# A change to a kernel

A Trainium2 kernel in raw Bass. Each change is traced through the code before it is run; then its result is given, and at the end why.

## The inputs

From the reference program:

~~~python
kernel_name = 'mk_sandwich_d2_jaxref_r8_4b14be'
~~~

The reference program's inputs, by name, type and shape:

~~~text
L0_attn_seq: float32 [2, 2048, 128]
L0_attn_norm_w: float32 [128]
L0_attn_w_qkv: float32 [128, 3072]
L0_attn_pm_k: float32 [16, 16, 64]
L0_attn_pm_v: float32 [16, 16, 64]
L0_attn_w_out: float32 [1024, 128]
L0_attn_b_out: float32 [128]
L0_ffn_g1: float32 [128]
L0_ffn_g2: float32 [128]
L0_ffn_Wq: float32 [128, 128]
L0_ffn_Wkc: float32 [32, 128]
L0_ffn_Wvc: float32 [32, 128]
L0_ffn_Wo: float32 [128, 128]
L0_ffn_Wr: float32 [8, 128]
L0_ffn_expert_bias: float32 [8]
L0_ffn_sW1: float32 [128, 128]
L0_ffn_sW2: float32 [128, 128]
L0_ffn_sW3: float32 [128, 128]
L0_ffn_eW1: float32 [8, 128, 128]
L0_ffn_eW2: float32 [8, 128, 128]
L0_ffn_eW3: float32 [8, 128, 128]
L1_attn_Wq: float32 [2, 128, 128]
L1_attn_Wk: float32 [128, 128]
L1_attn_Wv: float32 [128, 128]
L1_attn_Wo: float32 [128, 256]
L1_ffn_router_W: float32 [128, 8]
L1_ffn_router_b: float32 [8]
L1_ffn_ln_g: float32 [8, 128]
L1_ffn_ln_b: float32 [8, 128]
L1_ffn_W1: float32 [8, 128, 512]
L1_ffn_b1: float32 [8, 512]
L1_ffn_W2: float32 [8, 512, 128]
L1_ffn_b2: float32 [8, 128]
~~~

## The kernel

This version passes the check below. Parts that the changes do not touch are left out, as marked.

~~~python
import numpy as np
import concourse.bass as bass
import concourse.mybir as mybir
from contextlib import ExitStack
F32 = mybir.dt.float32
F32R = mybir.dt.float32r
BF16 = mybir.dt.bfloat16
U32 = mybir.dt.uint32
ALU = mybir.AluOpType
ACT = mybir.ActivationFunctionType
AXX = mybir.AxisListType.X
P = 128
D = 128
BATCH = 2
SEQ = 2048
TILES = BATCH * SEQ // P
BT = SEQ // P
BLK = 512
BPT = BLK // P
# ... lines 20 to 67 left out
def local_attention(nc, dr, X, g):
    m = Mem(nc, "a_")
    with m:
# ... lines 71 to 238 left out
        def place(n, s, i):
# ... lines 240 to 261 left out
        with nc.Block() as block:
# ... lines 263 to 411 left out
            def _(act):
# ... lines 413 to 421 left out
                def evacuate(a, s, *fills):
                    for i in fills:
                        F = (a * ST + s) * FILLS + i
# ... lines 425 to 464 left out
            def _(pe):
# ... lines 466 to 515 left out
                def fill(a, s, *fills):
                    T = a * ST + s
                    for i in fills:
# ... lines 519 to 524 left out
                        if kind == "pt":
                            for k in range(4 if q < 4 else 2):
                                part = pb[:, s, 4 * q + k, :] if q < 4 else ppm[:, s, k * P:(k + 1) * P]
# ... lines 528 to 646 left out
DK = D // HB
# ... lines 648 to 651 left out
NE = 8
# ... lines 653 to 660 left out
def mqa_attention(nc, dr, X, g, S, wq, wkv, ao):
    m = Mem(nc, "b1_")
    with m:
# ... lines 664 to 737 left out
        with nc.Block() as block:
            @block.vector
            def _(dve):
# ... lines 741 to 784 left out
                def q_low(V):
                    for hp in range(2):
                        dst = qs[V % 3][2 * DK:3 * DK, 2 * hp:2 * hp + 2, :]
# ... lines 788 to 795 left out
                def top(V):
# ... lines 797 to 819 left out
                for b in range(BATCH):
                    load(b)
                    V = b * UNITS
# ... lines 823 to 915 left out
            def _(pe):
# ... lines 917 to 1024 left out
                for b in range(BATCH):
                    load(b)
                    V = b * UNITS
# ... lines 1028 to 1067 left out
FIN_LAG = 15
POW_PART = 4
APPLY0 = (6, 7)
def ffn_mixture(nc, dr, X, g, S, w, ao):
    m = Mem(nc, "b2_")
    with m:
# ... lines 1074 to 1077 left out
        lg = m.sb("lg", [P, TILES, NE])
        gate = m.sb("gate", [P, TILES, NE])
        with Mem(nc, "b2a_") as t:
# ... lines 1081 to 1090 left out
            copied = t.sem("copied")
# ... lines 1092 to 1107 left out
            l_done = t.sem("l_done")
# ... lines 1109 to 1219 left out
        F = FinishNorm(m, by_rows=True)
# ... lines 1221 to 1238 left out
        NX = NE + 1
# ... lines 1240 to 1249 left out
        with nc.Block() as block:
# ... lines 1251 to 1314 left out
            def _(dve):
# ... lines 1316 to 1341 left out
                for t in range(ITEMS + FIN_LAG + APPLY0[-1] + 1):
# ... lines 1343 to 1346 left out
                    n, part = divmod(t - FIN_LAG, NX)
# ... lines 1348 to 1396 left out
class FinishNorm:
# ... lines 1398 to 1426 left out
    def row_stats(self, nc, dve, n, s, acc):
        o = n * self.N
        nc.vector.bn_stats(self.st[:, s, :], acc[:, s, :]).then_inc(self.step, 1)
        wait_alone(dve, self.step, o + 2 * s + 1, self.passed)
        nc.vector.bn_aggr(self.mv[:, s, :], self.st[:, s, :]).then_inc(self.step, 1)
        if s == BPT - 1:
            dve.wait_ge(self.step, o + 2 * BPT)
            nc.vector.tensor_scalar(self.ve[:, :], self.mv[:, :, 1], 1e-5, None, ALU.add).then_inc(self.step, 1)
    def applied(self, n, s):
        return (n * BPT + s + 1) * 2
    def apply(self, nc, dve, n, s, acc, X, tile):
        dve.wait_ge(self.powed, n + 1)
        nc.vector.tensor_scalar(acc[:, s, :], acc[:, s, :], self.mv[:, s, 0:1], self.rs[:, s:s + 1],
                                ALU.subtract, ALU.mult).then_inc(self.added, 1)
        dve.wait_ge(self.added, self.applied(n, s) - 1)
        xs = X[:, bass.ds(tile, 1), :]
        nc.vector.tensor_tensor(xs, xs, acc[:, s, None, :], ALU.add).then_inc(self.added, 1)
# ... lines 1444 to 1446 left out
class Router:
    def __init__(self, m, g, lg, gate, softmax_first):
        T = TILES
        self.g, self.lg, self.gate, self.first = g, lg, gate, softmax_first
        self.pr = m.sb("r_pr", [P, T, NE])
        self.mx = m.sb("r_mx", [P, T])
        self.top = m.sb("r_top", [P, T, 8])
        self.idx = m.sb("r_idx", [P, T, 8], U32)
        self.idf = m.sb("r_idf", [P, T, 2])
        self.df = m.sb("r_df", [P, T])
        self.ex = m.sb("r_ex", [P, T])
        self.wt = m.sb("r_wt", [P, 2, T])
        self.oh = m.sb("r_oh", [P, T, NE])
# ... lines 1460 to 1470 left out
    def vector(self, nc, dve):
        T, step, exps, iota = TILES, self.step, self.exps, self.g["iota"]
        lg, gate, pr, mx, top, idx, idf, df, ex, wt, oh = (
# ... lines 1474 to 1503 left out
        for k, dst in ((0, gate), (1, oh)):
# ... lines 1505 to 1511 left out
def ffn_layer0(nc, dr, X, g):
    with Mem(nc, "b_") as m:
# ... lines 1514 to 1519 left out
        with Mem(nc, "b0_") as t:
# ... lines 1521 to 1534 left out
            def flat(x, pat):
                a = x[:, :] if pat is None else x[tuple([slice(None)] * len(x.shape))].rearrange(pat)
                return a
            with nc.Block() as block:
                @block.sync
                def _(sp):
                    for dst, src in ((rq[:, :], "b_wq"), (rkv[:, :], "b_wkv"), (rr[:, :], "b_wr"), (r13[:, :], "b_w13"),
                                     (g12[:, :], "b_g12"), (r2[:, :, :], "b_w2"), (w["wo"][:, :], "b_wo"),
                                     (w["ebias"][:, :], "b_ebias"), (g["iota"][:, :], "iota")):
                        sp.dma_start(dst, dr[src]).then_inc(w_in, 16)
                    sp.wait_ge(w_in, 16 * 9)
                @block.vector
                def _(dve):
                    def weights():
# ... lines 1549 to 1552 left out
                        for k, (raw, dst, pat, _) in enumerate(sets):
                            dve.wait_ge(hi, k + 1)
                            nc.vector.tensor_tensor(flat(dst[1], pat), raw[:, :], flat(dst[0], pat).bitcast(F32),
                                                    ALU.subtract).then_inc(lo, 1)
                    stats_vector(nc, dve, X, S, 1e-6, weights)
                @block.gpsimd
                def _(pool):
                    stats_pool(nc, pool, S, rows=slice(1, 2))
                    pool.wait_ge(hi2, 1)
                    nc.gpsimd.tensor_tensor(w["w2"][1][:, :, :], r2[:, :, :], w["w2"][0][:, :, :].bitcast(F32),
                                            ALU.subtract).then_inc(lo, 1)
                @block.scalar
                def _(act):
                    act.wait_ge(w_in, 16 * 9)
                    nc.scalar.activation(w["w2"][0][:, :, :], r2[:, :, :], ACT.Copy).then_inc(hi2, 1)
                    for k, (raw, dst, pat, _) in enumerate(sets):
                        act.wait_ge(scaled, k + 1)
                        nc.scalar.activation(flat(dst[0], pat), raw[:, :], ACT.Copy).then_inc(hi, 1)
        mqa_attention(nc, dr, X, g, S, wq, wkv, ao)
# ... lines 1572 to 1579 stand in the diff
        wh = m.sb("wh", [P, NW, D], F32R)
        wl = m.sb("wl", [P, NW, D], F32R)
        wv = m.sb("wv", [P, D])
        wo = m.sb("wo", [P, HC, D])
        mask = m.sb("mask", [P, P], BF16)
        room = W.room
# ... lines 1586 to 1591 left out
        with Mem(nc, "c0_") as t:
# ... lines 1593 to 1599 left out
            with nc.Block() as block:
                @block.sync
                def _(sp):
                    sp.dma_start(raw[:, 0::2, :], dr["c_wkq"]).then_inc(w_in, 16)
                    for dst, src in ((wv[:, :], "c_wv"), (wo[:, :, :], "c_wo"), (mask[:, :], "mask1"),
                                     (cs[:, :, :, :], "cs1")):
                        sp.dma_start(dst, dr[src]).then_inc(c_in, 16)
                    sp.wait_ge(c_in, 16 * 4)
                @block.vector
                def _(dve):
                    def weights():
                        dve.wait_ge(w_in, 16)
                        for k in range(0, NW, 2):
                            src = raw[:, k, :].rearrange("p (n two) -> p n two", two=2)
                            dst = raw[:, k + 1, :].rearrange("p (n two) -> p n two", two=2)
                            nc.vector.tensor_scalar(dst[:, :, 0], src[:, :, 1], -1.0, None, ALU.mult).then_inc(rot, 1)
                            nc.vector.tensor_copy(dst[:, :, 1], src[:, :, 0]).then_inc(rot, 1)
                        dve.wait_ge(hi, 1)
                        nc.vector.tensor_tensor(wl[:, :, :], raw[:, :, :], wh[:, :, :].bitcast(F32),
                                                ALU.subtract).then_inc(lo, 1)
                    stats_vector(nc, dve, X, S, 1e-5, weights)
                @block.gpsimd
                def _(pool):
                    W.zero(nc)
                    LF.zero(nc)
                    stats_pool(nc, pool, S, rows=slice(0, 1))
# ... lines 1626 to 1645 left out
        F = FinishNorm(m, by_rows=True)
# ... lines 1647 to 1690 left out
        lg_b, tot_b, rank_b = misc[:, 3 * P:4 * P], misc[:, 0:SIZES[0] * NE], misc[:, 256:256 + SIZES[0] * NE]
        BACK = BATCH - 1
        with nc.Block() as block:
            @block.sync
            def _(sp):
                W.tables(sp, dr)
# ... lines 1697 to 1699 left out
                sp.wait_ge(rope_hi, BATCH * NR)
                sp.wait_ge(rope_lo, BATCH * NR)
                W.weights(sp, dr)
                W.wait(sp)
# ... lines 1704 to 1736 stand in the diff
                        dve.wait_ge(xt_mm, n - 1)
                    for s in range(BPT):
                        tile = bass.ds(n * BPT + s, 1)
                        nc.vector.tensor_scalar(xn[:, i % 2, s, :], X[:, tile, :], S.mean[:, tile, 0], S.r[:, tile],
                                                ALU.subtract, ALU.mult).then_inc(xn_ready, 1)
                def low(b, i):
                    dve.wait_ge(x_copied, (b * BB + i) * 2 + 2)
                    nc.vector.tensor_tensor(xl[:, i % 2, :], tb[:, i % 2, :], xh[:, i % 2, :].bitcast(F32),
                                            ALU.subtract).then_inc(xl_ready, 1)
# ... lines 1746 to 1751 left out
                def rope_low(b, q):
                    dve.wait_ge(rope_hi, b * NR + q + 1)
                    cols = slice(q // R * BLK, (q // R + 1) * BLK)
                    nc.vector.tensor_tensor(kql[:, q % R, cols], rp[:, q % 2, :], kqh[:, q % R, cols].bitcast(F32),
                                            ALU.subtract).then_inc(rope_lo, 1)
                def load(b):
# ... lines 1758 to 1760 left out
                    for i in range(BB):
# ... lines 1762 to 1765 left out
                            norm(b, i + 2)
                        rope(b, R * i + 1)
                        rope_low(b, R * i)
                        if i + 1 < BB:
# ... lines 1770 to 1775 stand in the diff
                    dve.wait_ge(s_mm, G + 1)
                    nc.vector.tensor_reduce(mp[:, u % 2, c:c + 1], sb4[:, (first[u] + c) % 4, 0:tiles_of(u, c) * P],
                                            AXX, ALU.max).then_inc(s_max, 1)
                def bias(b, u):
                    U = b * NU + u
                    dve.wait_ge(s_max, b * NC + first[u + 1])
                    nc.vector.tensor_reduce(mm[:, u % 2:u % 2 + 1], mp[:, u % 2, 0:chunks[u]], AXX,
# ... lines 1783 to 1786 left out
                def output(b, u):
# ... lines 1788 to 1790 left out
                    nc.vector.tensor_reduce(den[:, w:w + 1], ps[:, w, 0:chunks[u]], AXX, ALU.add).then_inc(den_step, 1)
# ... lines 1792 to 1796 left out
                def row_done(b, r):
# ... lines 1798 to 1802 left out
                    dve.wait_ge(y_copied, b * KT + r + 1)
                    F.row_stats(nc, dve, n, s, acc)
                def apply(b, r):
# ... lines 1806 to 1812 stand in the diff
                LF.start(nc, dve)
                for b in range(BATCH):
                    load(b)
# ... lines 1816 to 1818 left out
                    for u in range(NU):
                        for c, ahead, complete in steps_of(u):
                            if c < chunks[u]:
                                G = b * NC + first[u] + c
                                dve.wait_ge(pt_mm, G + 1)
                                if first[u] + c >= 2:
                                    dve.wait_ge(pv_mm, G - 1)
                                wd = tiles_of(u, c) * P
                                gi = (first[u] + c) % 2
                                nc.vector.tensor_copy(pt[:, gi, 0:wd], tb[:, gi, 0:wd]).then_inc(pt_copied, 1)
                            for a in ahead:
                                chunk_max(b, u + 1, a)
                            if complete:
# ... lines 1832 to 1837 stand in the diff
                    unit_out(b, NU - 1)
                    row_done(b, KT - 1)
                    for s in range(BPT):
                        apply(b, KT - BPT + s)
                    dve.wait_ge(F.added, F.applied(b * BB + BB - 1, BPT - 1))
            @block.gpsimd
            def _(pool):
# ... lines 1845 to 1851 left out
                for b in range(BATCH):
                    load(b)
                    if b == BACK:
                        LF.power(nc, pool, 0)
                        LF.power(nc, pool, 1)
                    for i in range(BB):
                        F.pool(nc, pool, b * BB + i, S)
                        if b == BACK and i == 0:
                            LF.power(nc, pool, 2)
                        if b == BACK and i == 1:
                            pool.wait_ge(W.cleared, 16)
# ... lines 1863 to 1869 stand in the diff
                def front(u):
                    number, late = divmod(u - FRONT_AT - 1, 2)
                    if late == 0 and 0 <= number < len(TURNS):
                        if number > 0:
# ... lines 1874 to 1888 stand in the diff
                    nc.scalar.activation(x32[:, i % 2, :], tb[:, i % 2, :], ACT.Copy).then_inc(x_copied, 1)
                def rope_high(b, q):
                    act.wait_ge(rope_add, b * NR + q + 1)
# ... lines 1892 to 1905 left out
                for b in range(BATCH):
                    load(b)
                    for u in range(NU):
# ... lines 1909 to 1912 left out
                        for c in range(chunks[u]):
# ... lines 1914 to 1917 left out
                            if b == BACK and c == 0:
                                front(u)
                        if b == BACK:
# ... lines 1921 to 1927 left out
            def _(pe):
# ... lines 1929 to 1958 left out
                def scores(b, u, c):
# ... lines 1960 to 1963 left out
                    qs = slice(qt * P, (qt + 1) * P)
                    wd = max(2, tiles_of(u, c)) * P
                    ks = slice(c * BLK, c * BLK + wd)
# ... lines 1967 to 1983 left out
                def values(b, u, c):
# ... lines 1985 to 1989 left out
                    for a in range(nt):
                        last = nc.tensor.matmul(pv[:, 0:D], pt[:, k % 2, a * P:(a + 1) * P], v[:, c * BPT + a, :],
                                                start=(c == 0 and a == 0), stop=(c == chunks[u] - 1 and a == nt - 1))
# ... lines 1993 to 2005 stand in the diff
                    if odd == 0 and 0 <= number < len(TURNS):
                        pe.wait_ge(LF.copied, number + 1)
                    if odd == 0 and number == SECOND_LOGITS:
# ... lines 2009 to 2015 stand in the diff
                    if b == BACK:
                        front_read(2 * r + 2)
                    if r > 0:
# ... lines 2019 to 2028 left out
                for b in range(BATCH):
# ... lines 2030 to 2033 left out
                    for u in range(NU):
# ... lines 2035 to 2047 left out
                        if b == BACK:
# ... lines 2049 to 2053 left out
FC = FF // P
BACK_ROWS = [qt for k in range(BT // 2) for qt in (2 * k, 2 * k + 1, BT - 2 - 2 * k, BT - 1 - 2 * k)][:BT]
ORDER = list(range(BT)) + [BT + qt for qt in BACK_ROWS]
SIZES = (BT + BPT, BT - BPT)
START = (0, SIZES[0])
MOST = SIZES[0]
# ... lines 2060 to 2062 left out
PAD = 16
# ... lines 2064 to 2067 left out
FIRST = (SIZES[0] * P * 2 - NE * (RS - 1) + RS - 1) // RS
EARLY = SIZES[0] * P * 2 // RS + NE - 1
# ... lines 2070 to 2072 left out
WRING = 4
XRING = 13
XLEAD = 4
TRASH = ITEMS * RS
# ... lines 2077 to 2085 stand in the diff
SOON = SIZES[0] // BPT
FSTEPS = 2 * BPT + 1
class LastWeights:
    def __init__(self, m):
# ... lines 2090 to 2098 left out
        self.table = m.sb("table", [P, TABLE])
# ... lines 2100 to 2107 left out
    def tables(self, sp, dr):
        for dst, src in ((self.wr[:, :], "d_wr"), (self.rbias[:, :], "d_rbias"), (self.tri[:, :], "d_tri"), (self.ones[:, :], "d_ones"),
                         (self.table[:, :], "d_table"), (self.ids[:, :, :], "d_ids")):
            sp.dma_start(dst, dr[src]).then_inc(self.tables_in, 16)
        sp.wait_ge(self.blanked, 1)
        sp.dma_start(dr["d_xs"].rearrange("(p r c) d -> p r (c d)", p=P, c=2),
                     self.blank[:, None, :].to_broadcast([P, (BLOCKS + 1) * RS // (2 * P), 2 * RW])).then_inc(self.cleared, 16)
    def weights(self, sp, dr):
        for dst, src in ((self.lng[:, :], "d_lng"), (self.lnb[:, :], "d_lnb"), (self.b1raw[:, :, :], "d_b1"),
                         (self.wt[:, :, 0:FF], "d_w1"), (self.wt[:, :, FF:2 * FF], "d_w2"), (self.wt[:, :, 2 * FF + FC:WW], "d_b2")):
            sp.dma_start(dst, dr[src]).then_inc(self.loaded, 16)
# ... lines 2119 to 2123 left out
T_E = slice(0, NE)
T_CAP = slice(NE, 2 * NE)
T_OVER = slice(2 * NE, 4 * NE)
T_FULL = slice(4 * NE, 6 * NE)
T_ROW = slice(6 * NE, 7 * NE)
T_SEG = slice(7 * NE, 9 * NE)
T_I16 = slice(9 * NE, 11 * NE)
T_SLOT = slice(11 * NE, 11 * NE + ITEMS)
T_AT = slice(11 * NE + ITEMS, 11 * NE + 2 * ITEMS)
T_SPARE = slice(11 * NE + 2 * ITEMS, 11 * NE + 4 * ITEMS)
# ... lines 2134 to 2143 left out
class LastFront:
    def __init__(self, m, X, g, W):
        self.X, self.W, self.g = X, W, g
# ... lines 2147 to 2151 left out
        self.lg = m.sb("lg", [P, MOST, NE])
        self.top = m.sb("top", [P, MOST, 8])
        self.idx = m.sb("idx", [P, MOST, 8], U32)
        self.idf = m.sb("idf", [P, MOST, 2])
        self.df = m.sb("df", [P, MOST])
        self.ex = m.sb("ex", [P, MOST])
        self.den = m.sb("den", [P, MOST])
        self.oh = m.sb("oh", [P, 2, MOST, NE])
        self.ohs = m.sb("ohs", [P, MOST, NE])
        self.pre = m.sb("pre", [P, 2, PAD + MOST, NE])
        self.rank = m.sb("rank", [P, 2, MOST, NE])
        self.place = m.sb("place", [P, 2, MOST, NE])
        self.posf = m.sb("posf", [P, 2, MOST])
        self.posu = m.sb("posu", [P, 2, TILES], U32)
        self.base = m.sb("base", [P, NE])
# ... lines 2167 to 2172 left out
        self.copied = m.sem("copied")
        self.l_mm = m.sem("l_mm")
        self.l_scaled = m.sem("l_scaled")
        self.l_done = m.sem("l_done")
        self.choice = m.sem("choice")
        self.exps = m.sem("exps")
        self.count_mm = m.sem("count_mm")
        self.arr = m.sem("arr")
# ... lines 2181 to 2183 left out
    def row_stats(self, nc, dve, c):
        S = self.S
        for i in range(*CHUNKS[c]):
            nc.vector.bn_stats(S.bst[:, i, :], self.X[:, ORDER[i], :]).then_inc(S.step, 1)
    def variances(self, nc, dve, c):
        S = self.S
        at, n = STEPS_AT[c], CHUNKS[c][1] - CHUNKS[c][0]
        tiles = slice(*CHUNKS[c])
        for i in range(*CHUNKS[c]):
            dve.wait_ge(S.step, at + i - tiles.start + 1)
            nc.vector.bn_aggr(S.mean[:, i, :], S.bst[:, i, :]).then_inc(S.step, 1)
        dve.wait_ge(S.step, at + 2 * n)
        nc.vector.tensor_scalar(S.vt[:, tiles], S.mean[:, tiles, 1], 1e-5, 1e-5, ALU.add, ALU.mult).then_inc(S.step, 1)
        nc.vector.tensor_scalar(S.ve[:, 0, tiles], S.mean[:, tiles, 1], 1e-5, None, ALU.add).then_inc(S.step, 1)
        dve.wait_ge(S.step, at + 2 * n + 2)
        nc.vector.tensor_tensor(S.ve[:, 1, tiles], S.vt[:, tiles], S.mean[:, tiles, 1], ALU.add).then_inc(S.step, 1)
    def power(self, nc, pool, c):
        S = self.S
        n = CHUNKS[c][1] - CHUNKS[c][0]
        tiles = slice(*CHUNKS[c])
# ... lines 2204 to 2206 left out
    def zero(self, nc):
        nc.gpsimd.memset(self.pre[:, :, :, :], 0.0).then_inc(self.zeroed, 1)
    def numbers(self, nc, dve, h):
        dve.wait_ge(self.W.tables_in, 16 * 6)
        nc.vector.tensor_copy(self.xr[h][:, :, :, D], self.W.ids[:, :, START[h]:START[h] + SIZES[h]]).then_inc(self.ids_in, 1)
    def scales(self, nc, dve, part):
        S, inv, nbias = self.S, self.inv, self.nbias
        a, b, powers = PARTS[part]
        tiles = slice(a, b)
# ... lines 2216 to 2219 left out
        dve.wait_ge(self.inv_step, 3 * part + 2)
        nc.vector.tensor_tensor(inv[:, tiles], inv[:, tiles], S.r[:, tiles], ALU.mult).then_inc(self.inv_step, 1)
    def rows_scalar(self, nc, act, h, tiles, k, part):
        act.wait_ge(self.inv_step, 3 * part + 3)
        done = self.rows_done[h] if k == 0 else self.twin
        for i in tiles:
            nc.scalar.activation(self.xr[h][:, k, i - START[h], 0:D], self.X[:, ORDER[i], :], ACT.Identity,
                                 bias=self.nbias[:, i:i + 1], scale=self.S.rr[:, i:i + 1]).then_inc(done, 1)
    def rows_vector(self, nc, dve, h, tiles, powers):
        S = self.S
        dve.wait_ge(S.powed, powers)
        for i in tiles:
            nc.vector.tensor_scalar(self.xr[h][:, 0, i - START[h], 0:D], self.X[:, ORDER[i], :], S.mean[:, i, 0:1], S.rr[:, i:i + 1],
                                    ALU.subtract, ALU.mult).then_inc(self.rows_done[h], 1)
# ... lines 2234 to 2238 left out
    def copy_turned(self, nc, act, number, dst, bank):
        act.wait_ge(self.turned, number + 1)
        nc.scalar.activation(dst, bank, ACT.Copy).then_inc(self.copied, 1)
    def product(self, nc, pe, number, tiles, nt, lg_b):
# ... lines 2243 to 2249 stand in the diff
        n = SIZES[h]
        pe.wait_ge(self.choice, CHOICE_AT[h] + 2 * n + 5)
        ohs = self.ohs[:, 0:n, :].rearrange("p t e -> p (t e)")
        nc.tensor.matmul(tot_b, self.W.ones[:, :], ohs, start=True, stop=True)
        nc.tensor.matmul(rank_b, self.W.tri[:, :], ohs, start=True, stop=True).then_inc(self.count_mm, 1)
    def logits(self, nc, dve, h, a, b, part, products, lg_b):
        lg, inv = self.lg, self.inv
        dve.wait_ge(self.l_mm, products)
        dve.wait_ge(self.inv_step, 3 * part + 3)
        nc.vector.tensor_tensor(lg[:, a - START[h]:b - START[h], :], lg_b[:, 0:(b - a) * NE].rearrange("p (t e) -> p t e", e=NE),
                                inv[:, a:b, None].to_broadcast([P, b - a, NE]), ALU.mult).then_inc(self.l_scaled, 1)
    def biased(self, nc, dve, h, scaled):
# ... lines 2262 to 2285 stand in the diff
        nc.scalar.activation(self.ex[:, 0:n], self.df[:, 0:n], ACT.Exp).then_inc(self.exps, 1)
    def gates(self, nc, dve, h):
        xr, choice, ex = self.xr[h], self.choice, self.ex
        n = SIZES[h]
        o = CHOICE_AT[h] + 2 * n + 5
        dve.wait_ge(self.exps, h + 1)
        nc.vector.tensor_scalar(self.den[:, 0:n], ex[:, 0:n], 1.0, None, ALU.add).then_inc(choice, 1)
        dve.wait_ge(choice, o + 1)
        nc.vector.reciprocal(xr[:, 0, :, D + 1], self.den[:, 0:n]).then_inc(choice, 1)
        dve.wait_ge(choice, o + 2)
        nc.vector.tensor_tensor(xr[:, 1, :, D + 1], ex[:, 0:n], xr[:, 0, :, D + 1], ALU.mult).then_inc(choice, 1)
        dve.wait_ge(choice, o + 3)
        nc.vector.tensor_tensor(xr[:, :, :, D + 2], xr[:, :, :, D + 1],
                                self.inv[:, None, START[h]:START[h] + n].to_broadcast([P, 2, n]), ALU.mult).then_inc(choice, 1)
    def read_counts(self, nc, dve, h, tot_b, rank_b):
        n = SIZES[h]
        dve.wait_ge(self.zeroed, 1)
        dve.wait_ge(self.count_mm, h + 1)
        nc.vector.tensor_copy(self.pre[:, 0, PAD:PAD + n, :], tot_b.rearrange("p (t e) -> p t e", e=NE)).then_inc(self.arr, 1)
# ... lines 2305 to 2333 stand in the diff
                if k > 0:
                    pool.wait_ge(self.twin, i + 1)
                nc.gpsimd.indirect_dma_start(dr["d_xs"], bass.IndirectOffsetOnAxis(ap=self.posu[:, k, i:i + 1], axis=0),
                                             self.xr[h][:, k, i - START[h], :], None).then_inc(self.sent[h], 16)
    def placed(self, pool, h):
        pool.wait_ge(self.ids_in, h + 1)
        pool.wait_ge(self.choice, CHOICE_AT[h + 1])
        pool.wait_ge(self.arr, ARR_AT[h + 1])
def ffn_layer1(nc, dr, X, g, W, F, out):
    with Mem(nc, "d_") as m:
        wt, lng, lnb, table, S, pre = W.wt, W.lng, W.lnb, W.table, F.S, F.pre
        F.xr.append(m.sb("xr1", [P, 2, SIZES[1], RW]))
# ... lines 2346 to 2380 left out
        n1 = SIZES[1] * NE
        lg_b, tot_b, rank_b, bias_b = bk[:, 1, 0:PAD * NE], bk[:, 3, 0:n1], bk[:, 5, 0:n1], bk[:, 7, 0:NE * FC]
# ... lines 2383 to 2413 left out
        with nc.Block() as block:
# ... lines 2415 to 2476 left out
            def _(act):
# ... lines 2478 to 2483 left out
                F.rows_scalar(nc, act, 1, range(START[1], TILES), 1, 3)
# ... lines 2485 to 2528 left out
            @block.gpsimd
            def _(pool):
                nc.gpsimd.memset(cum[:, :, :], 0.0).then_inc(zeroed, 1)
# ... lines 2532 to 2537 stand in the diff
                    pool.wait_ge(fstep, (n + 1) * FSTEPS)
                    nc.gpsimd.tensor_tensor(frs[:, n % 2, :], fve[:, n % 2, :], S.half[:, 0:BPT], ALU.pow).then_inc(fpow, 1)
                for j in range(ITEMS):
# ... lines 2541 to 2551 left out
            def _(dve):
                def expert_bias():
                    dve.wait_ge(b_mm, 1)
                    nc.vector.tensor_tensor(wt[:, :, 2 * FF:2 * FF + FC], bias_b.rearrange("p (e c) -> p e c", c=FC), W.b1raw[:, :, :],
                                            ALU.add).then_inc(b_done, 1)
                def first_slots():
                    e16 = slice(0, NE)
# ... lines 2559 to 2563 left out
                    nc.vector.tensor_tensor(F.base[:, :], total[:, 0, :], table[:, T_CAP], ALU.add).then_inc(tab_a, 1)
                    nc.vector.tensor_tensor(least[:, :, :], total[:, 0, :, None].to_broadcast([P, NE, W2]),
                                            table[:, None, T_FULL].to_broadcast([P, NE, W2]), ALU.is_ge).then_inc(tab_a, 1)
                    nc.vector.tensor_tensor(over[:, :, :], total[:, 0, :, None].to_broadcast([P, NE, W2]),
                                            table[:, None, T_OVER].to_broadcast([P, NE, W2]), ALU.is_gt).then_inc(tab_a, 1)
                    dve.wait_ge(tab_a, 4)
                    nc.vector.tensor_reduce(cum[:, 0, NE:2 * NE], least[:, :, :], AXX, ALU.add).then_inc(tab_a, 1)
                    nc.vector.tensor_reduce(offset[:, NE:2 * NE], over[:, :, :], AXX, ALU.add).then_inc(tab_a, 1)
                    for k in range(3):
                        src, dst = cum[:, k % 2, :], cum[:, 1 - k % 2, :]
                        dve.wait_ge(tab_a, 6 + k)
                        nc.vector.tensor_tensor(dst[:, NE:2 * NE], src[:, NE:2 * NE], src[:, NE - 2 ** k:2 * NE - 2 ** k],
# ... lines 2576 to 2578 left out
                    nc.vector.tensor_tensor(past[:, 0:n, e16], table[:, T_SLOT][:, 0:n, None].to_broadcast([P, n, NE]),
                                            cum[:, 1, None, NE:2 * NE].to_broadcast([P, n, NE]), ALU.is_ge).then_inc(tab_a, 1)
                    nc.vector.scalar_tensor_tensor(value[:, 0, e16], filled, -float(P), table[:, T_ROW], ALU.mult,
                                                   ALU.add).then_inc(tab_a, 1)
                    dve.wait_ge(tab_a, 12)
                    nc.vector.tensor_tensor(offset[:, e16], capped[:, NE:2 * NE], capped[:, NE - 1:2 * NE - 1],
                                            ALU.subtract).then_inc(tab_a, 1)
                    nc.vector.tensor_reduce(which[:, 0:n], past[:, 0:n, e16], AXX, ALU.add).then_inc(tab_a, 1)
                    dve.wait_ge(tab_a, 14)
                    nc.vector.tensor_tensor(pick[:, 0:n, e16], table[:, None, T_E].to_broadcast([P, n, NE]),
                                            which[:, 0:n, None].to_broadcast([P, n, NE]), ALU.is_equal).then_inc(tab_a, 1)
# ... lines 2590 to 2597 left out
                def other_slots():
                    n, w = LATE, 2 * NE
                    new = slice(w, 2 * w)
# ... lines 2601 to 2610 left out
                    for k in range(4):
                        src, dst = seg[:, k % 2, :], seg[:, 1 - k % 2, :]
# ... lines 2613 to 2688 left out
                def apply(n):
                    dve.wait_ge(normed, (n + 1) * BPT)
                    for t in range(0, BPT, 2):
                        at = ORDER[n * BPT + t]
                        pair = X[:, at:at + 2, :].rearrange("p t d -> p (t d)")
                        last = nc.vector.tensor_tensor(pair, pair, fin[:, n % 2, t * D:(t + 2) * D], ALU.add)
                    last.then_inc(applied, 1)
# ... lines 2696 to 2842 left out
def build_program(nc, dr, out):
    with Mem(nc, "g_") as gm:
        X = gm.sb("X", [P, TILES, D])
# ... lines 2846 to 2849 left out
        with Mem(nc, "w_") as wm:
            W = LastWeights(wm)
            F = LastFront(wm, X, g, W)
# ... lines 2853 to 2859 left out
    dr = {k: nc.dram_tensor(k, v.shape, mybir.dt.from_np(v.dtype), kind="ExternalInput").ap()
          for k, v in arrays.items()}
# ... lines 2862 to 2868 left out
~~~

## The check

Each version is built for the chip and then run in the instruction-level simulator with its race detector on. The run must end, and the outputs must be finite and agree with the reference within bounds. A version can fail by a data race, a semaphore race, a deadlock, NaN or inf, wrong values, a read of memory that it has not written, or a refusal by the build. The simulator fills memory that was never written with NaN and refuses most reads of bytes that still belong to an earlier tile. The race detector takes semaphore waits and drains, with what follows from them, as order. Queue order serves between TensorE's matmuls and transposes, except in the row-tile case below; on another engine it does not order a compute instruction's write after an earlier compute instruction's read, whatever the distance. It also counts as data races, when nothing orders them, two engines on one PSUM bank and 32-partition quadrant, reads included; two matmuls from different row tiles of one tiling mode into one bank and quadrant; and two Pool instructions in which different Q7 cores both read or both write the same 16 partitions, the cores being counted from each operand's start partition. A wait on an engine's compute instruction covers its earlier compute instructions. Most reads of SBUF or PSUM bytes last written under another tensor's name are refused, padding included.

## Change 1, to the kernel above

~~~diff
--- before.py
+++ after.py
@@ -1572,8 +1572,8 @@
         ffn_mixture(nc, dr, X, g, S, w, ao)
 HC = 2
 SCALE_C = float(D) ** -0.5
-FRONT_AT = 5
-SEND_FIRST = 8
+FRONT_AT = 3
+SEND_FIRST, SEND_SECOND = 5, 18
 def causal_attention(nc, dr, X, g, W, LF):
     with Mem(nc, "c_") as m:
         NW = 2 * (1 + HC)
@@ -1704,33 +1704,61 @@
             @block.vector
             def _(dve):
                 def front(u):
-                    if u < 2:
-                        LF.row_stats(nc, dve, u)
-                        LF.variances(nc, dve, u)
-                    if u == 3:
+                    if u == 0:
                         LF.scales(nc, dve, 0)
                         LF.numbers(nc, dve, 0)
-                    if u == 13:
+                    if u == 11:
                         LF.row_stats(nc, dve, 2)
                         LF.variances(nc, dve, 2)
-                    if u == 15:
+                    if u == 12:
                         LF.scales(nc, dve, 1)
-                    if u == FRONT_AT + 2 * SECOND_LOGITS:
-                        dve.wait_ge(LF.copied, SECOND_LOGITS + 1)
-                        LF.logits(nc, dve, 0, 0, PAD, 0, SECOND_LOGITS, lg_b)
-                    if u == LOGITS_AT:
-                        LF.logits(nc, dve, 0, PAD, SIZES[0], 1, len(TURNS), lg_b)
-                        LF.biased(nc, dve, 0, 2)
-                        LF.choose(nc, dve, 0)
-                    if u == LOGITS_AT + 1:
+                    if u == COUNT_AT + 1:
                         LF.gates(nc, dve, 0)
-                    if u == LOGITS_AT + 2:
-                        LF.read_counts(nc, dve, 0, tot_b, rank_b)
-                        LF.arrange(nc, dve, 0)
                     if u == 29:
                         LF.row_stats(nc, dve, 3)
                     if u == 30:
                         LF.variances(nc, dve, 3)
+                def between(u, c):
+                    if (u, c) == (FRONT_AT + 2 * SECOND_LOGITS + 1, 0):
+                        dve.wait_ge(LF.copied, SECOND_LOGITS + 1)
+                        LF.logits(nc, dve, 0, 0, ONE_READ, 0, SECOND_LOGITS, lg_b)
+                    if u == LOGITS_AT:
+                        if c == 0:
+                            LF.logits(nc, dve, 0, ONE_READ, SIZES[0], 1, len(TURNS), lg_b)
+                            LF.biased(nc, dve, 0, 2)
+                        if c in (1, 2):
+                            LF.best(nc, dve, 0, 10 * c - 10, 10 * c)
+                        if c == 3:
+                            LF.lead(nc, dve, 0)
+                    if u == LOGITS_AT + 1:
+                        LF.find(nc, dve, 3 * c, 3 * c + 3)
+                    if u == LOGITS_AT + 2:
+                        LF.find(nc, dve, 12 + 2 * c, 14 + 2 * c)
+                    if u == COUNT_AT:
+                        if c == 0:
+                            LF.find(nc, dve, 18, SIZES[0])
+                            LF.experts(nc, dve, 0)
+                        if c == 1:
+                            LF.marks(nc, dve, 0)
+                        if c == 2:
+                            LF.both_marks(nc, dve, 0)
+                    if u == COUNT_AT + 1:
+                        if c == 0:
+                            LF.read_counts(nc, dve, 0, tot_b, rank_b)
+                        if c == 1:
+                            LF.from_start(nc, dve, 0)
+                            LF.scan(nc, dve, 0, 0, 1)
+                        if c == 2:
+                            LF.scan(nc, dve, 0, 1, 3)
+                        if c == 3:
+                            LF.scan(nc, dve, 0, 3, SCANS[0])
+                    if u == COUNT_AT + 2:
+                        if c == 0:
+                            LF.rows_of(nc, dve, 0)
+                        if c == 1:
+                            LF.chosen_rows(nc, dve, 0)
+                        if c == 2:
+                            LF.positions(nc, dve, 0)
                 def norm(b, i):
                     n = b * BB + i
                     if i >= 2:
@@ -1770,6 +1798,9 @@
                             low(b, i + 1)
                         rope(b, R * i + 2)
                         rope_low(b, R * i + 1)
+                        if b == BACK and i in (1, 2):
+                            LF.row_stats(nc, dve, i - 1)
+                            LF.variances(nc, dve, i - 1)
                     rope_low(b, NR - 1)
                 def chunk_max(b, u, c):
                     G = b * NC + first[u] + c
@@ -1806,7 +1837,10 @@
                     F.apply(nc, dve, b * BB + r // BPT, r % BPT, acc, X, b * BT + rows[r])
                 def unit_out(b, u):
                     k = u - 1 - 2 * BPT
-                    if k >= 0 and k % (2 * BPT) < BPT:
+                    if k in (0, 1):
+                        apply(b, 2 * k)
+                        apply(b, 2 * k + 1)
+                    if k >= 2 * BPT and k % (2 * BPT) < BPT:
                         apply(b, k // (2 * BPT) * BPT + k % (2 * BPT))
                     if u % 2 == 0 and u > 0:
                         row_done(b, u // 2 - 1)
@@ -1832,6 +1866,8 @@
                                 bias(b, u + 1)
                             if c == 1 and u > 0:
                                 unit_out(b, u - 1)
+                            if b == BACK:
+                                between(u, c)
                         output(b, u)
                         if b == BACK:
                             front(u)
@@ -1863,7 +1899,8 @@
                             LF.placed(pool, 0)
                             LF.send(nc, pool, dr, 0, range(0, SEND_FIRST))
                         if b == BACK and i == 2:
-                            LF.send(nc, pool, dr, 0, range(SEND_FIRST, SIZES[0]))
+                            LF.send(nc, pool, dr, 0, range(SEND_FIRST, SEND_SECOND))
+                        if b == BACK and i == 3:
                             LF.power(nc, pool, 3)
             @block.scalar
             def _(act):
@@ -1874,15 +1911,14 @@
                             act.wait_ge(LF.l_mm, number)
                         width = len(TURNS[number]) * P
                         LF.copy_turned(nc, act, number, LF.nt[:, 0:width], misc[:, 0:width])
-                    if u == LOGITS_AT + 1:
+                    if u == LOGITS_AT + 2:
                         LF.spread(nc, act, 0)
                 def rows(u):
-                    k, part = divmod(u - 4, 4)
+                    k, part = divmod(u - 1, 4)
                     if 0 <= k < 2:
                         LF.rows_scalar(nc, act, 0, range(part * BPT, (part + 1) * BPT), k, 0)
-                    if u == 16:
-                        for k in range(2):
-                            LF.rows_scalar(nc, act, 0, range(PAD, SIZES[0]), k, 1)
+                    if u in (13, 14):
+                        LF.rows_scalar(nc, act, 0, range(PAD, SIZES[0]), u - 13, 1)
                 def copies(b, i):
                     act.wait_ge(xt_mm, b * BB + i + 1)
                     nc.scalar.activation(xh[:, i % 2, :], tb[:, i % 2, :], ACT.Copy).then_inc(x_copied, 1)
@@ -1993,13 +2029,13 @@
                     last.then_inc(pv_mm, 1)
                 def front(u):
                     number, odd = divmod(u - FRONT_AT, 2)
-                    if odd == 0 and 0 <= number <= len(TURNS) + 1:
+                    if odd == 0 and 0 <= number <= len(TURNS) or u == COUNT_AT:
                         pe.wait_ge(y_copied, BACK * KT + u // 2)
                         if 0 < number <= len(TURNS):
                             LF.product(nc, pe, number - 1, TURNS[number - 1], LF.nt, lg_b)
                         if number < len(TURNS):
                             LF.turn(nc, pe, 0, TURNS[number], misc)
-                        if number == len(TURNS) + 1:
+                        if u == COUNT_AT:
                             LF.count(nc, pe, 0, tot_b, rank_b)
                 def front_read(u):
                     number, odd = divmod(u - 1 - FRONT_AT, 2)
@@ -2009,7 +2045,7 @@
                         pe.wait_ge(LF.l_scaled, 1)
                     if odd == 0 and number == len(TURNS):
                         pe.wait_ge(LF.l_scaled, 2)
-                    if odd == 0 and number == len(TURNS) + 1:
+                    if u == COUNT_AT + 1:
                         pe.wait_ge(LF.arr, 2)
                 def turn(b, r):
                     pe.wait_ge(o_ready, b * NU + 2 * r + 2)
@@ -2077,9 +2113,11 @@
 CHOICE_AT = [sum(2 * n + 9 for n in SIZES[:h]) for h in range(BATCH + 1)]
 SCANS = [(n - 1).bit_length() for n in SIZES]
 ARR_AT = [sum(9 + k for k in SCANS[:h]) for h in range(BATCH + 1)]
-TURNS = [(0, 1, 2), (3, 4, 5), (6, 7, 8), (9, 10, 11), (12, 13, 14), (15,), (16, 17, 18), (19,)]
-SECOND_LOGITS = 6
-LOGITS_AT = FRONT_AT + 2 * len(TURNS)
+TURNS = [(0, 1, 2), (3, 4, 5), (6, 7, 8), (9, 10, 11), (12, 13, 14), (15, 16, 17), (18, 19)]
+SECOND_LOGITS = 5
+ONE_READ = 15
+LOGITS_AT = FRONT_AT + 2 * len(TURNS) + 1
+COUNT_AT = LOGITS_AT + 3
 TAB_A = 19
 TAB_B = 22
 MIX_AT = 31
@@ -2243,7 +2281,7 @@
         pe.wait_ge(self.W.tables_in, 16 * 6)
         pe.wait_ge(self.copied, number + 1)
         for s, t in enumerate(tiles):
-            t = t % PAD
+            t = t % ONE_READ
             last = nc.tensor.matmul(lg_b[:, t * NE:(t + 1) * NE], nt[:, s * P:(s + 1) * P], self.W.wr[:, :], start=True, stop=True)
         last.then_inc(self.l_mm, 1)
     def count(self, nc, pe, h, tot_b, rank_b):
@@ -2262,24 +2300,38 @@
         lg = self.lg[:, 0:SIZES[h], :]
         dve.wait_ge(self.l_scaled, scaled)
         nc.vector.tensor_tensor(lg, lg, self.W.rbias[:, None, :].to_broadcast([P, SIZES[h], NE]), ALU.add).then_inc(self.l_done, 1)
+    def best(self, nc, dve, h, a, b):
+        dve.wait_ge(self.l_done, h + 1)
+        for t in range(a, b):
+            nc.vector.max(self.top[:, t, :], self.lg[:, t, :]).then_inc(self.choice, 1)
+    def lead(self, nc, dve, h):
+        n = SIZES[h]
+        dve.wait_ge(self.choice, CHOICE_AT[h] + n)
+        nc.vector.tensor_tensor(self.df[:, 0:n], self.top[:, 0:n, 1], self.top[:, 0:n, 0], ALU.subtract).then_inc(self.choice, 1)
+    def find(self, nc, dve, a, b):
+        for t in range(a, b):
+            nc.vector.max_index(self.idx[:, t, :], self.top[:, t, :], self.lg[:, t, :]).then_inc(self.choice, 1)
+    def experts(self, nc, dve, h):
+        n = SIZES[h]
+        dve.wait_ge(self.choice, CHOICE_AT[h] + 2 * n + 1)
+        nc.vector.tensor_copy(self.idf[:, 0:n, :], self.idx[:, 0:n, 0:2]).then_inc(self.choice, 1)
+    def marks(self, nc, dve, h):
+        n = SIZES[h]
+        dve.wait_ge(self.choice, CHOICE_AT[h] + 2 * n + 2)
+        for k in range(2):
+            nc.vector.tensor_tensor(self.oh[:, k, 0:n, :], self.W.table[:, None, T_E].to_broadcast([P, n, NE]),
+                                    self.idf[:, 0:n, k:k + 1].to_broadcast([P, n, NE]), ALU.is_equal).then_inc(self.choice, 1)
+    def both_marks(self, nc, dve, h):
+        n = SIZES[h]
+        dve.wait_ge(self.choice, CHOICE_AT[h] + 2 * n + 4)
+        nc.vector.tensor_tensor(self.ohs[:, 0:n, :], self.oh[:, 0, 0:n, :], self.oh[:, 1, 0:n, :], ALU.add).then_inc(self.choice, 1)
     def choose(self, nc, dve, h):
-        top, idx, idf, lg, oh, choice = self.top, self.idx, self.idf, self.lg, self.oh, self.choice
-        o, n = CHOICE_AT[h], SIZES[h]
-        dve.wait_ge(self.l_done, h + 1)
-        for t in range(n):
-            nc.vector.max(top[:, t, :], lg[:, t, :]).then_inc(choice, 1)
-        dve.wait_ge(choice, o + n)
-        nc.vector.tensor_tensor(self.df[:, 0:n], top[:, 0:n, 1], top[:, 0:n, 0], ALU.subtract).then_inc(choice, 1)
-        for t in range(n):
-            nc.vector.max_index(idx[:, t, :], top[:, t, :], lg[:, t, :]).then_inc(choice, 1)
-        dve.wait_ge(choice, o + 2 * n + 1)
-        nc.vector.tensor_copy(idf[:, 0:n, :], idx[:, 0:n, 0:2]).then_inc(choice, 1)
-        dve.wait_ge(choice, o + 2 * n + 2)
-        for k in range(2):
-            nc.vector.tensor_tensor(oh[:, k, 0:n, :], self.W.table[:, None, T_E].to_broadcast([P, n, NE]),
-                                    idf[:, 0:n, k:k + 1].to_broadcast([P, n, NE]), ALU.is_equal).then_inc(choice, 1)
-        dve.wait_ge(choice, o + 2 * n + 4)
-        nc.vector.tensor_tensor(self.ohs[:, 0:n, :], oh[:, 0, 0:n, :], oh[:, 1, 0:n, :], ALU.add).then_inc(choice, 1)
+        self.best(nc, dve, h, 0, SIZES[h])
+        self.lead(nc, dve, h)
+        self.find(nc, dve, 0, SIZES[h])
+        self.experts(nc, dve, h)
+        self.marks(nc, dve, h)
+        self.both_marks(nc, dve, h)
     def spread(self, nc, act, h):
         n = SIZES[h]
         act.wait_ge(self.choice, CHOICE_AT[h] + n + 1)
@@ -2305,29 +2357,41 @@
         nc.vector.tensor_copy(self.rank[:, 0, 0:n, :], rank_b.rearrange("p (t e) -> p t e", e=NE)).then_inc(self.arr, 1)
     def totals(self, h):
         return self.pre[:, SCANS[h] % 2, PAD + SIZES[h] - 1, :]
+    def from_start(self, nc, dve, h):
+        rank, n = self.rank[:, :, 0:SIZES[h], :], SIZES[h]
+        start = self.W.table[:, None, T_CAP] if h == 0 else self.base[:, None, :]
+        dve.wait_ge(self.arr, ARR_AT[h] + 2)
+        nc.vector.tensor_tensor(rank[:, 1], rank[:, 0], start.to_broadcast([P, n, NE]), ALU.add).then_inc(self.arr, 1)
+    def scan(self, nc, dve, h, a, b):
+        pre, o, n = self.pre, ARR_AT[h], SIZES[h]
+        new = slice(PAD, PAD + n)
+        for k in range(a, b):
+            src, dst = pre[:, k % 2, :, :], pre[:, 1 - k % 2, :, :]
+            dve.wait_ge(self.arr, o + (1 if k == 0 else 3 + k))
+            nc.vector.tensor_tensor(dst[:, new, :], src[:, new, :], src[:, PAD - 2 ** k:PAD - 2 ** k + n, :],
+                                    ALU.add).then_inc(self.arr, 1)
+    def rows_of(self, nc, dve, h):
+        rank, o, n, scans = self.rank[:, :, 0:SIZES[h], :], ARR_AT[h], SIZES[h], SCANS[h]
+        dve.wait_ge(self.arr, o + 3 + scans)
+        nc.vector.tensor_tensor(rank[:, 0], rank[:, 1], self.pre[:, scans % 2, PAD - 1:PAD - 1 + n, :], ALU.add).then_inc(self.arr, 1)
+    def chosen_rows(self, nc, dve, h):
+        rank, o, n, scans = self.rank[:, :, 0:SIZES[h], :], ARR_AT[h], SIZES[h], SCANS[h]
+        dve.wait_ge(self.arr, o + 4 + scans)
+        for k in range(2):
+            nc.vector.tensor_tensor(self.place[:, k, 0:n, :], rank[:, 0], self.oh[:, k, 0:n, :], ALU.mult).then_inc(self.arr, 1)
+    def positions(self, nc, dve, h):
+        o, n, scans = ARR_AT[h], SIZES[h], SCANS[h]
+        for k in range(2):
+            dve.wait_ge(self.arr, o + 5 + scans + k)
+            nc.vector.tensor_reduce(self.posf[:, k, 0:n], self.place[:, k, 0:n, :], AXX, ALU.add).then_inc(self.arr, 1)
+        dve.wait_ge(self.arr, o + 8 + scans)
+        nc.vector.tensor_copy(self.posu[:, :, START[h]:START[h] + n], self.posf[:, :, 0:n]).then_inc(self.arr, 1)
     def arrange(self, nc, dve, h):
-        pre, place, arr = self.pre, self.place, self.arr
-        o, n, scans = ARR_AT[h], SIZES[h], SCANS[h]
-        rank = self.rank[:, :, 0:n, :]
-        new = slice(PAD, PAD + n)
-        start = self.W.table[:, None, T_CAP] if h == 0 else self.base[:, None, :]
-        dve.wait_ge(arr, o + 2)
-        nc.vector.tensor_tensor(rank[:, 1], rank[:, 0], start.to_broadcast([P, n, NE]), ALU.add).then_inc(arr, 1)
-        for k in range(scans):
-            src, dst = pre[:, k % 2, :, :], pre[:, 1 - k % 2, :, :]
-            dve.wait_ge(arr, o + (1 if k == 0 else 3 + k))
-            nc.vector.tensor_tensor(dst[:, new, :], src[:, new, :], src[:, PAD - 2 ** k:PAD - 2 ** k + n, :],
-                                    ALU.add).then_inc(arr, 1)
-        dve.wait_ge(arr, o + 3 + scans)
-        nc.vector.tensor_tensor(rank[:, 0], rank[:, 1], pre[:, scans % 2, PAD - 1:PAD - 1 + n, :], ALU.add).then_inc(arr, 1)
-        dve.wait_ge(arr, o + 4 + scans)
-        for k in range(2):
-            nc.vector.tensor_tensor(place[:, k, 0:n, :], rank[:, 0], self.oh[:, k, 0:n, :], ALU.mult).then_inc(arr, 1)
-        for k in range(2):
-            dve.wait_ge(arr, o + 5 + scans + k)
-            nc.vector.tensor_reduce(self.posf[:, k, 0:n], place[:, k, 0:n, :], AXX, ALU.add).then_inc(arr, 1)
-        dve.wait_ge(arr, o + 8 + scans)
-        nc.vector.tensor_copy(self.posu[:, :, START[h]:START[h] + n], self.posf[:, :, 0:n]).then_inc(arr, 1)
+        self.from_start(nc, dve, h)
+        self.scan(nc, dve, h, 0, SCANS[h])
+        self.rows_of(nc, dve, h)
+        self.chosen_rows(nc, dve, h)
+        self.positions(nc, dve, h)
     def send(self, nc, pool, dr, h, tiles):
         for i in tiles:
             for k in range(2):
@@ -2532,6 +2596,7 @@
                 nc.gpsimd.memset(seg[:, :, :], 0.0).then_inc(zeroed, 1)
                 nc.gpsimd.memset(capped[:, :], 0.0).then_inc(zeroed, 1)
                 F.power(nc, pool, 4)
+                F.send(nc, pool, dr, 0, range(SEND_SECOND, SIZES[0]))
                 F.placed(pool, 1)
                 F.send(nc, pool, dr, 1, range(START[1], TILES))
                 def power(n):
~~~

### Trace

1. The diff, hunk by hunk.
- Constants: `FRONT_AT` 5→3; `SEND_FIRST` 8→5; new `SEND_SECOND` 18.
- DVE `front`/`between`: `LF` work moves inside units; touches `choice`, `arr`, `l_scaled`, bank `misc`.
- DVE `load`: statistics of chunks 0 and 1 move into the load of batch 1.
- `unit_out`: rows 0 to 3 are applied two per unit.
- Pool: sends become 0-4, 5-17, then 18-19 in `ffn_layer1`.
- ACT: `spread` at `LOGITS_AT + 2`; `rows` from unit 1; tiles 16-19 at units 13 and 14.
- PE `front`/`front_read`: count at `COUNT_AT`.
- `TURNS` has seven entries; `SECOND_LOGITS` 5; `ONE_READ` 15; `product` takes `t % ONE_READ` instead of `t % PAD`.
- `choose` and `arrange` are split into methods.

2. Numbers. BT=16, SIZES=(20,12), START=(0,20), PAD=16, SCANS=[5,4]. LOGITS_AT = 3+14+1 = 18, COUNT_AT = 21. CHOICE_AT=[0,49,82], ARR_AT=[0,14,27].

3. Early statistics. Do they read X before batch 0 is final? Batch 0 ends with `dve.wait_ge(F.added, F.applied(b * BB + BB - 1, BPT - 1))`, before DVE enters `load(1)`. For tiles below 16, ORDER[i]=i. Chunk order stays 0,1,2,3, so `STEPS_AT` stays aligned. Pool runs `LF.power` 0 and 1 after its load, and DVE's `scales(0)` at unit 0 follows. Closed on the printed lines.

4. Applies. `unit_out(b,8)` does `row_done(b,3)`. `unit_out(b,9)` has k=0: rows 0,1; `unit_out(b,10)` has k=1: rows 2,3. Later k=8..11 gives rows 4..7 and k=16..19 gives rows 8..11; the tail does 12..15. The order of `added` is unchanged. `apply` waits `powed` n+1. Unit 11 reaches `unit_out(b,10)` at c=1, and `row_stats(2)` comes in its closing `front`, so group 0 is applied by then.

5. Choice counts for h=0. `best` 0-9 and 10-19 gives 20; `lead` waits 20 and makes 21. `find` needs twenty increments to reach 41, which `experts` waits on; then 42, marks 44, both 45. PE `count` waits 2·20+5=45. `gates` adds four, 49. These agree with CHOICE_AT[1]=49, provided `steps_of` yields c=0..3 at unit 18, exactly four steps at 19, exactly three at 20 and at least three at 21. `steps_of`, `chunks` and `rows` are left out, so this cannot be closed.

6. Arrange counts. `read_counts` 2, `from_start` 3, scans 4..8 with waits 1,4,5,6,7; `rows_of` waits 8 and makes 9; `chosen_rows` 11; `positions` waits 10 and 11, makes 13, waits 13 and makes 14. ARR_AT[1]=14. Each scan's wait also covers the previous scan's read of the bytes it overwrites. Closed, again given four steps at unit 22, and at least three at unit 23.

7. PSUM bank `misc`. DVE reads `lg_b` at (14,0) after `copied` 6, so ACT's read of turn 5 is finished. `front_read(14)` gives number 5 and waits `l_scaled` 1 before PE's turn of row 6. At u=18 number is 7 and PE waits `l_scaled` 2; at u=22 it waits `arr` 2. Product 5 overwrites column 0 at unit 15, after that wait. Can PE's turn block the transposes that DVE needs at (14,0)? The place of `turn(b,r)` in the PE loop is left out. PE's `front(u)` is guarded at unit level after those lines, consistent with `count` at unit 21 following the unit's transposes. No finding.

8. ACT rows. Tiles 0-15, k=0, are written at units 1-4 and k=1 at units 5-8; tiles 16-19 at 13 and 14. `scales(1)` at unit 12 makes `inv_step` 6, which `rows_scalar(...,1)` waits on. Turn 0 at unit 3 needs tiles 0-2, written at unit 1. Turn 5 at unit 13 needs tiles 16,17, written in ACT's unit 13. ACT's unit 13 needs no turn-5 result, since that copy is at ACT unit 14. No cycle shows.

9. Sends. The three ranges cover 0-19 once, so the total on `sent[0]` is unchanged. The last range is issued in Pool order after `placed(0)` had been waited. `xr`, `posu` and the semaphores belong to the outer `LF`. Closes.

10. `product`, first for h=0. Tiles 0-14 go to columns 0-14; 15-19 go to columns 0-4. `logits(...,0,ONE_READ,...)` reads 15 tiles from column 0, and `logits(...,ONE_READ,SIZES[0],...)` reads five from column 0. They agree.

11. `product` is a shared method without h. Who else uses it? `ffn_layer1` makes `lg_b = bk[:, 1, 0:PAD*NE]`, sixteen slots, for a half of only twelve tiles, while its neighbours use `n1 = SIZES[1] * NE`. Sixteen slots are what `t % PAD` needs for tiles 20..31: 20→4, 25→9, 31→15. `logits` reads `lg_b[:, 0:(b - a) * NE]` from the start of what it is given, so such a caller must hand it a slice beginning at slot 4. The call itself is left out; the width is the evidence.

12. With `t % ONE_READ`: 20→5, 25→10, 29→14, 30→0, 31→1. The diff changes only Pool in `ffn_layer1`. A reader starting at slot 4 takes tile 20 from slot 4, columns 32-39, and tile 31 from slot 15, columns 120-127. No product writes slot 4 or 15 any more. Tile 21 would get tile 20's logits.

13. Could the products of the second half pass shifted tile numbers 0..11? Then both moduli agree and nothing breaks. That would not explain sixteen slots, nor a modulus that takes global indices in the first half. The lines that decide are hidden, but the width favours global indices.

14. What does the unwritten slot hold? `product` uses `start=True`, and the Trainium skill's PSUM page says such a matmul clears only the has-written bits, not data, so the skipped columns stay as they were. Bytes there are either never written or last written under an attention tensor's name. `logits` with `ALU.mult` on DVE would be the first read, and the check refuses it. Were `bk` bank 1 written in full earlier, the result would be wrong values instead.

15. Weighing. The counts, bank waits and sends of the first half agree with their constants. Two risks remain: the unseen step counts, which would stop the run, and the slot shift in the second half. The step layout (4, 4, 3, with the leftover find at unit 21) looks fitted to known counts, so the second ranks higher. Forecast: the second half's logits most likely read PSUM columns that its products no longer write, so the version is expected to fail on an unwritten or foreign read, with real doubt because the call is not visible.

Verdict before the run: it reads memory that it has not written, or goes out of bounds (chance of passing: 40 in 100).

### Result

The version deadlocked.

~~~text
DeadlockException: Deadlock detected!
simulate(): machine quiescent with 8 timeline(s) still parked — deadlock:
  Core 0: DVE waits for PE, PE waits for DVE.
  The program has branches, so an instruction said to be still to come may never run.
  Core 0: DVE is stuck at I-20986 (TensorReduce, kernel.py:1808): mc_s_mm (Sem140) is 117 and must be >= 118. PE I-24574 (Matmult, kernel.py:48) would add 1, but comes 5 instructions after I-24568, where PE is stuck; 42 more instructions would add to it.
  Core 0: PE is stuck at I-24568 (EventSemaphore, just before kernel.py:2057): mw_l_scaled (Sem117) is 0 and must be >= 1. DVE I-20990 (TensorTensor, kernel.py:2297) would add 1, but comes 2 instructions after I-20986, where DVE is stuck; 2 more instructions would add to it.
  Core 0: PL is stuck at I-21752 (TensorTensor, kernel.py:1446): mc_fstep (Sem125) is 49 and must be >= 54. DVE I-21033 (BNStats, kernel.py:1429) would add 1, but comes 27 instructions after I-20986, where DVE is stuck; 22 more instructions would add to it.
  Core 0: ACT is stuck at I-22297 (Activation, kernel.py:1960): mc_ot_mm (Sem149) is 22 and must be >= 23. PE I-24570 (Matmult, kernel.py:2057) would add 1, but comes 2 instructions after I-24568, where PE is stuck; 9 more instructions would add to it.
  Core 0: SP is stuck at I-25341 (EventSemaphore): barrier_Pool_Activation_PE_DVE_SP_release (Sem97) is 0 and must be >= 1. PL I-25344 (EventSemaphore, just before kernel.py:30) would add
~~~

## Trying a fix

DVE stands in `chunk_max` on `s_mm` 118 while PE stands on `l_scaled` 1. PE's wait is `front_read(14)` inside `turn(b, 6)`, since (14-1-3)/2 = 5 = `SECOND_LOGITS`. The score matmul for 118 follows it. DVE's `logits`, which supplies `l_scaled`, now stands in `between(14, 0)`, behind the `ahead` maxima of step 0. ACT on `ot_mm` and Pool on `fstep` only follow; SP's line is cut. The move of `logits` from the closing `front` of unit 13's counterpart set it off. The same order stands at unit 18 (`l_scaled` 2) and unit 22 (`arr` 2). A repair can do these bank reads before the next unit's `ahead` maxima; closing `front` calls of units 13, 17 and 21 keep the old relation to PE. Separately, `t % ONE_READ` likely shifts the second half's slots, as steps 11 and 12 found.

~~~diff
--- before.py
+++ after.py
@@ -1715,4 +1715,12 @@
                     if u == COUNT_AT + 1:
                         LF.gates(nc, dve, 0)
+                    if u == FRONT_AT + 2 * SECOND_LOGITS:
+                        dve.wait_ge(LF.copied, SECOND_LOGITS + 1)
+                        LF.logits(nc, dve, 0, 0, ONE_READ, 0, SECOND_LOGITS, lg_b)
+                    if u == LOGITS_AT - 1:
+                        LF.logits(nc, dve, 0, ONE_READ, SIZES[0], 1, len(TURNS), lg_b)
+                        LF.biased(nc, dve, 0, 2)
+                    if u == COUNT_AT:
+                        LF.read_counts(nc, dve, 0, tot_b, rank_b)
                     if u == 29:
                         LF.row_stats(nc, dve, 3)
@@ -1720,11 +1728,5 @@
                         LF.variances(nc, dve, 3)
                 def between(u, c):
-                    if (u, c) == (FRONT_AT + 2 * SECOND_LOGITS + 1, 0):
-                        dve.wait_ge(LF.copied, SECOND_LOGITS + 1)
-                        LF.logits(nc, dve, 0, 0, ONE_READ, 0, SECOND_LOGITS, lg_b)
                     if u == LOGITS_AT:
-                        if c == 0:
-                            LF.logits(nc, dve, 0, ONE_READ, SIZES[0], 1, len(TURNS), lg_b)
-                            LF.biased(nc, dve, 0, 2)
                         if c in (1, 2):
                             LF.best(nc, dve, 0, 10 * c - 10, 10 * c)
@@ -1744,6 +1746,4 @@
                             LF.both_marks(nc, dve, 0)
                     if u == COUNT_AT + 1:
-                        if c == 0:
-                            LF.read_counts(nc, dve, 0, tot_b, rank_b)
                         if c == 1:
                             LF.from_start(nc, dve, 0)
@@ -2282,5 +2282,5 @@
         pe.wait_ge(self.copied, number + 1)
         for s, t in enumerate(tiles):
-            t = t % ONE_READ
+            t = t % (ONE_READ if t < START[1] else PAD)
             last = nc.tensor.matmul(lg_b[:, t * NE:(t + 1) * NE], nt[:, s * P:(s + 1) * P], self.W.wr[:, :], start=True, stop=True)
         last.then_inc(self.l_mm, 1)
~~~

The three bank reads now precede the `ahead` maxima that need PE past its `front_read`, as in the passing kernel, and their inputs come from PE in units 13, 17 and 21 and from ACT at the start of unit 14. Tiles 20 to 31 keep their old slots. The main risk is the left-out `steps_of`: `lead`, `find` and the last scans need exact step counts at units 18 to 23, and a missing step would give a second deadlock. Chance of passing: 54 in 100.

The patched version passed the check.

The run confirms that the three bank reads in DVE's closing `front` calls of units 13, 17 and 21 end the deadlock; the patched version was not run on a chip. This cures the fault and gives up the placing of those reads inside units. The messages show only the cycle at unit 14; those at units 18 and 22 rest on the left-out `steps_of` and were not tried apart. The feared step counts did not stop the run. The modulus hunk rested on a left-out call, so a slot shift is not proven.

## Why change 1 failed

The rule is the code's own: on an in-order engine an increment must not stand behind a wait whose supplier is itself queued behind a wait for that increment. It is a real semaphore cycle, and the Trainium skill's page on hangs names unsatisfiable semaphore waits among the causes of a hang on a chip.

Before the change, DVE issued the first logits at the end of unit 17, one unit ahead of PE's wait in unit 18.

The trace in hindsight. Step 7 went wrong. It computed the right wait, `front_read(14)` with number 5 and `l_scaled` 1, then asked only about "the transposes that DVE needs". It did not ask what else DVE has to pass before `between(14, 0)`, and closed with "No finding".

The kernel prints `chunk_max(b, u + 1, a)` above the place where the diff adds `between(u, c)`, and `chunk_max` waits on `s_mm`, which PE's matmuls raise. The deleted `if u == FRONT_AT + 2 * SECOND_LOGITS` against the new `+ 1` shows the increment moved from the unit before PE's wait into the unit of that wait.

Steps 11 to 14 built the forecast on the width of `lg_b` in `ffn_layer1`. That width does not show which tile numbers the left-out call passes; numbers counted from the half's start, as in step 13, would make both moduli agree. Step 15 was wrong that only two risks remained, since it took over the missing finding of step 7. It named a stop from unseen step counts, a different cause from this cycle, and the patched version passes with those steps unchanged.

To carry over. When work that increments a semaphore is moved later in an in-order engine's stream, list every wait now ahead of it and check that no engine must itself pass that semaphore before satisfying one of them.
